# A change to a kernel

A Trainium2 kernel in raw Bass. Each change is traced through the code before it is run; then its result is given, and at the end why.

## The inputs

From the reference program:

~~~python
kernel_name = 'mk_adj_preln_d4_adj_r2_ff6ac5'
~~~

The reference program's inputs, by name, type and shape:

~~~text
x: float32 [8, 1024, 128]
adj: int32 [1024, 1024]
L0_gnn_Wq: float32 [128, 128]
L0_gnn_bq: float32 [128]
L0_gnn_Wk: float32 [128, 128]
L0_gnn_bk: float32 [128]
L0_gnn_Wv: float32 [128, 128]
L0_gnn_bv: float32 [128]
L0_gnn_Wo: float32 [128, 128]
L0_gnn_bo: float32 [128]
L0_gnn_gamma: float32 [128]
L0_gnn_beta: float32 [128]
L1_gnn_W: float32 [128, 128]
L1_gnn_a: float32 [256, 1]
L2_gnn_W: float32 [128, 128]
L2_gnn_a: float32 [256, 1]
L3_gnn_mlp1_w: float32 [128, 256]
L3_gnn_mlp1_b: float32 [256]
L3_gnn_mlp2_w: float32 [256, 128]
L3_gnn_mlp2_b: float32 [128]
L3_gnn_W_fc: float32 [256, 256]
L3_gnn_a_fc: float32 [512, 1]
L3_gnn_W_hand: float32 [128, 128]
L3_gnn_a_hand: float32 [256, 1]
~~~

## The kernel

This version passes the check below. Parts that the changes do not touch are left out, as marked.

~~~python
import math
from contextlib import ExitStack
import concourse.bass as bass
from concourse import mybir
F32 = mybir.dt.float32
F32R = mybir.dt.float32r
BF16 = mybir.dt.bfloat16
I32 = mybir.dt.int32
ALU = mybir.AluOpType
ACT = mybir.ActivationFunctionType
AX_X = mybir.AxisListType.X
P = 128
# ... lines 13 to 16 left out
def nth(b, per, k):
    return b * per + k
# ... lines 19 to 37 left out
def pipelined(eng, batches, step, lead):
    looped = batches - lead
    assert looped % 2 == 0 and looped >= 2
    with eng.Fori(0, looped // 2) as pair:
        for s in (0, 1):
            step(pair * 2 + s, s, pair, lead)
    for b in range(looped, batches):
        step(b, b % 2, b // 2, batches - 1 - b)
def masks_phase(nc, adj, clip_high, edge_bias, ident, NT, N):
    with ExitStack() as ctx:
        ph = Phase(nc, ctx, "high" if clip_high is not None else "bias")
# ... lines 49 to 95 left out
                for c in range(NT):
                    dve.wait_ge(turn_done, c + 1)
                    dve.tensor_scalar(clip_high[:, c, :], turned[:, c % 2, 0:N], CLIP_HI - CLIP_LO, CLIP_LO, ALU.mult,
                                      ALU.add).then_inc(high_made, 1)
class Norm:
    def __init__(self, ph, NT, F, buffers=2):
        self.ph, self.NT, self.F = ph, NT, F
        self.x = ph.sb("ln_x", [P, buffers, NT, F])
        self.stats = ph.sb("ln_stats", [P, NT, 6])
        self.mv = ph.sb("ln_mean_var", [P, NT, 2])
        self.var_eps = ph.sb("ln_var_eps", [P, NT])
        self.rstd = ph.sb("ln_rstd", [P, NT])
        self.minus_half = ph.sb("ln_minus_half", [P, NT])
        self.nmr = ph.sb("ln_minus_mean_rstd", [P, NT])
        self.y = ph.sb("ln_y", [P, NT, F])
        self.x_here = [ph.sem(f"x_here{i}") for i in range(buffers)]
        self.stats_made = ph.sem("ln_stats_made")
        self.mv_made = ph.sem("ln_mv_made")
        self.eps_added = ph.sem("ln_eps_added")
        self.rstd_made = ph.sem("ln_rstd_made")
        self.const_made = ph.sem("ln_const_made")
        self.nmr_made = ph.sem("ln_nmr_made")
        self.y_made = ph.sem("ln_y_made")
    def vector(self, dve, b, s, turn):
        self.statistics(dve, b, s, turn)
        self.scale(dve, b, s)
    def statistics(self, dve, b, s, turn):
        NT = self.NT
        dve.wait_ge(self.x_here[s], nth(turn, 16, 16))
        for t in range(NT):
            dve.bn_stats(self.stats[:, t, :], self.x[:, s, t, :]).then_inc(self.stats_made, 1)
        self.ph.wait_apart(dve, self.stats_made, nth(b, NT, NT))
        for t in range(NT):
            dve.bn_aggr(self.mv[:, t, :], self.stats[:, t, :]).then_inc(self.mv_made, 1)
        dve.wait_ge(self.mv_made, nth(b, NT, NT))
        dve.tensor_scalar(self.var_eps[:], self.mv[:, :, 1], LN_EPS, None, ALU.add).then_inc(self.eps_added, 1)
    def scale(self, dve, b, s):
        NT = self.NT
        dve.wait_ge(self.rstd_made, nth(b, 1, 1))
        for t in range(NT):
            dve.tensor_scalar(self.y[:, t, :], self.x[:, s, t, :], self.mv[:, t, 0:1], self.rstd[:, t:t + 1],
                              ALU.subtract, ALU.mult).then_inc(self.y_made, 1)
    def minus_mean(self, dve, b):
# ... lines 139 to 144 stand in the diff
    def gpsimd(self, pool, b):
        pool.wait_ge(self.eps_added, nth(b, 1, 1))
        pool.tensor_tensor(self.rstd[:], self.var_eps[:], self.minus_half[:], ALU.pow).then_inc(self.rstd_made, 1)
def gat_phase(nc, tag, B, N, F, edge_bias, ident, W, a, x_in, x_out, kind, resid=None, hT_in=None):
    NT = N // P
    HB = NT // 2
    FE = F + 1
    normed = kind != "hand"
    TB = NT
    with ExitStack() as ctx:
        ph = Phase(nc, ctx, tag)
        wa = ph.sb("wa", [P, FE + P])
        w_in = ph.sb("w_in", [P, F])
        wT = ph.sb("wT", [P, F])
        a_in = ph.sb("a_in", [F, 2])
        wa2 = ph.sb("wa2", [P, 1])
        ln = Norm(ph, NT, F, buffers=1)
        x = ph.sb("x", [P, 2, NT, F])
        x_here = [ph.sem("x_again0"), ph.sem("x_again1")]
        if not normed:
            rs = ph.sb("rs", [P, 2, NT, F])
            rs_here = [ph.sem("rs_here0"), ph.sem("rs_here1")]
            hT_here = ph.sem("hT_here")
        hT = ph.sb("hT", [P, N])
        H = ph.sb("H", [P, 2, NT, FE])
        s2row = ph.sb("s2row", [P, N])
        s2row4 = ph.sb("s2row4", [P, N])
        y = ph.sb("y", [P, NT, N])
        u = ph.sb("u", [P, NT])
        s1m4 = ph.sb("s1m4", [P, NT])
        z = ph.sb("z", [P, NT])
        mx = ph.sb("mx", [P, NT])
        shift = ph.sb("shift", [P, NT])
        t_buf = ph.sb("t_buf", [P, TB, N])
        pr = ph.sb("pr", [P, NT, N])
        den = ph.sb("den", [P, 2, NT])
        rden = ph.sb("rden", [P, NT])
        prT = ph.sb("prT", [P, 2, NT, P])
        v = ph.sb("v", [P, 2, HB, F])
        vneg = ph.sb("vneg", [P, 2, HB, F])
        vexp = ph.sb("vexp", [P, 2, HB, F])
        res = ph.sb("res", [P, 2, HB, F])
        minus1 = ph.sb("minus1", [P, 1])
        minus1_made = ph.sem("minus1_made")
        work = ph.ps("work", [P, 2, 512])
        turned = ph.ps("turned", [P, 2, N])
        acc = ph.ps("acc", [P, 2, HB, F])
        w_here = ph.sem("w_here")
        w_turned = ph.sem("w_turned")
        wT_made = ph.sem("wT_made")
        wa_done = ph.sem("wa_done")
        wa_copied = ph.sem("wa_copied")
        wext_made = ph.sem("wext_made")
        work_full = ph.sem("work_full")
        hT_made = ph.sem("hT_made")
        s2_made = ph.sem("s2_made")
        H_made = ph.sem("H_made")
        y_max = ph.sem("y_max")
        s1m4_made = ph.sem("s1m4_made")
        z_made = ph.sem("z_made")
        mx_made = ph.sem("mx_made")
        shift_made = ph.sem("shift_made")
        t_made = ph.sem("t_made")
        pr_made = ph.sem("pr_made")
        turn_done = ph.sem("turn_done")
        prT_made = ph.sem("prT_made")
        weighed = ph.sem("weighed")
        rden_made = ph.sem("rden_made")
        v_made = ph.sem("v_made")
        vneg_made = ph.sem("vneg_made")
        vexp_made = ph.sem("vexp_made")
        vexp2_made = ph.sem("vexp2_made")
        sum_made = ph.sem("sum_made")
        sum2_made = ph.sem("sum2_made")
        res_made = ph.sem("res_made")
        stored = [ph.sem("stored0"), ph.sem("stored1")]
        block = ctx.enter_context(nc.Block())
        JOBS = 5 if normed else 4
        H_JOBS = [(0, 3), (3, 3), (6, 2)]
# ... lines 224 to 230 stand in the diff
            for k in range(2):
                sp.dma_start(a_in[:, k:k + 1], a[k * F:(k + 1) * F, :]).then_inc(w_here, 16)
            def load(b, s):
                sp.dma_start(x[:, s, :, :], rows(x_in, b)).then_inc(x_here[s], 16)
                if not normed:
                    sp.dma_start(rs[:, s, :, :], rows(resid, b)).then_inc(rs_here[s], 16)
            def load_input(b):
                first = isinstance(b, int) and b == 0
                if normed:
                    if not first:
                        ph.wait_apart(sp, ln.y_made, nth(b, NT, 0))
                    sp.dma_start(ln.x[:, 0, :, :], rows(x_in, b)).then_inc(ln.x_here[0], 16)
                else:
                    if not first:
                        ph.wait_apart(sp, work_full, nth(b, JOBS, 0))
                    sp.dma_start(hT[:], hT_in[b]).then_inc(hT_here, 16)
            load_input(0)
            load(0, 0)
            load_input(1)
# ... lines 250 to 259 stand in the diff
            pipelined(sp, B, step, 4)
            for k in range(2):
                sp.wait_ge(stored[k], 16 * B + 16)
        @block.gpsimd
        def _(pool):
            pool.sem_inc(weighed, 2)
            pool.sem_inc(prT_made, 2)
            pool.sem_inc(v_made, NT)
            pool.sem_inc(rden_made, 1)
            for k in range(2):
                pool.sem_inc(stored[k], 16)
            if kind == "hand":
                pool.memset(minus1[:], -1.0).then_inc(minus1_made, 1)
            if normed:
# ... lines 274 to 283 stand in the diff
            dve.wait_ge(w_turned, 1)
            dve.tensor_copy(wT[:], work[:, 0, 0:F]).then_inc(wT_made, 1)
            dve.tensor_copy(wa[:, 0:F], w_in[:]).then_inc(wext_made, 1)
            dve.wait_ge(wa_done, 1)
            dve.tensor_copy(wa2[:], work[:, 1, 1:2]).then_inc(wa_copied, 1)
            dve.tensor_copy(wa[:, F:FE], work[:, 1, 0:1]).then_inc(wext_made, 1)
            dve.wait_ge(wa_copied, 1)
            dve.tensor_copy(wa[:, FE:FE + P], wa2[:].broadcast_to([P, P])).then_inc(wext_made, 1)
            def maxima(b, t0, t1):
                if t0 == 0 and (not isinstance(b, int) or b > 0):
                    dve.wait_ge(t_made, nth(b, NT, 0))
                if t0 == 0:
                    ph.wait_apart(dve, s2_made, nth(b, 2, 2))
                for t in range(t0, t1):
                    dve.tensor_tensor_reduce(y[:, t, :], s2row[:], edge_bias[:, t, :], 1.0, -3.0e38, ALU.add,
                                             ALU.max, u[:, t:t + 1]).then_inc(y_max, 1)
            def shifts(b, s):
                dve.wait_ge(H_made, nth(b, 3, 3))
                if not isinstance(b, int) or b > 0:
                    dve.wait_ge(t_made, nth(b, NT, 0))
                s1 = H[:, s, :, F]
                dve.tensor_scalar(s1m4[:], s1, -4.0, None, ALU.mult).then_inc(s1m4_made, 1)
                dve.wait_ge(y_max, nth(b, NT, NT))
                dve.tensor_tensor(z[:], s1, u[:], ALU.add).then_inc(z_made, 1)
                dve.wait_ge(z_made, nth(b, 1, 1))
                dve.scalar_tensor_tensor(out=mx[:], in0=z[:], scalar=SLOPE, in1=z[:], op0=ALU.mult,
                                         op1=ALU.max).then_inc(mx_made, 1)
                dve.wait_ge(mx_made, nth(b, 1, 1))
                if not isinstance(b, int) or b > 0:
                    dve.wait_ge(pr_made, nth(b, NT, 0))
                dve.tensor_tensor(shift[:], s1, mx[:], ALU.subtract).then_inc(shift_made, 1)
                dve.wait_ge(s1m4_made, nth(b, 1, 1))
            def t_tile(b, t):
                if not isinstance(b, int) or b > 0 or t >= TB:
                    dve.wait_ge(pr_made, nth(b, NT, t + 1 - TB))
                dve.scalar_tensor_tensor(out=t_buf[:, t % TB, :], in0=s2row4[:], scalar=s1m4[:, t:t + 1],
                                         in1=y[:, t, :], op0=ALU.max, op1=ALU.add).then_inc(t_made, 1)
            def divide(b, s, k):
                if k == 0:
                    dve.wait_ge(pr_made, nth(b, NT, NT))
                    dve.reciprocal(rden[:], den[:, s, :]).then_inc(rden_made, 1)
                    dve.wait_ge(rden_made, nth(b, 1, 1) + 1)
                dve.wait_ge(weighed, nth(b, NT, (k + 1) * HB) + 2)
                dve.wait_ge(stored[k], nth(b, 16, 16))
                for q in range(HB):
                    t = k * HB + q
                    dve.tensor_scalar(v[:, k, q, :], acc[:, k, q, :], rden[:, t:t + 1], None,
                                      ALU.mult).then_inc(v_made, 1)
                dve.wait_ge(v_made, nth(b, NT, (k + 1) * HB) + NT)
                if kind != "plain":
                    dve.tensor_scalar(vneg[:, k, :, :], v[:, k, :, :], 0.0, None, ALU.min).then_inc(vneg_made, 1)
            def post(b, s, half, k):
                xs = x[:, s, k * HB:(k + 1) * HB, :]
                if k == 0:
                    dve.wait_ge(x_here[s], nth(half, 16, 16))
                if kind == "plain":
                    dve.tensor_tensor(res[:, k, :, :], v[:, k, :, :], xs, ALU.add).then_inc(res_made, 1)
                    return
                dve.wait_ge(vexp_made, nth(b, 2, k + 1))
                dve.scalar_tensor_tensor(out=v[:, k, :, :], in0=v[:, k, :, :], scalar=0.0, in1=vexp[:, k, :, :],
                                         op0=ALU.max, op1=ALU.add).then_inc(sum_made, 1)
                dve.wait_ge(sum_made, nth(b, 2, k + 1))
                if kind == "elu":
                    dve.scalar_tensor_tensor(out=res[:, k, :, :], in0=v[:, k, :, :], scalar=-1.0, in1=xs,
                                             op0=ALU.add, op1=ALU.add).then_inc(res_made, 1)
                    return
                if k == 0:
                    dve.wait_ge(rs_here[s], nth(half, 16, 16))
                dve.scalar_tensor_tensor(out=vneg[:, k, :, :], in0=v[:, k, :, :], scalar=-1.0,
                                         in1=rs[:, s, k * HB:(k + 1) * HB, :], op0=ALU.add,
                                         op1=ALU.add).then_inc(sum2_made, 1)
# ... lines 355 to 369 stand in the diff
                t_tile(0, t)
            maxima(1, 0, NT)
# ... lines 372 to 405 stand in the diff
                    act.wait_ge(t_made, nth(b, NT, 0))
                act.activation(s2row[:], whole, ACT.Copy).then_inc(s2_made, 1)
                act.activation(s2row4[:], whole, ACT.Copy, scale=4.0).then_inc(s2_made, 1)
            def take_H(b, s):
                for i, (t0, n) in enumerate(H_JOBS):
                    act.wait_ge(work_full, nth(b, JOBS, JOBS - 2 + i))
                    act.activation(H[:, s, t0:t0 + n, :],
                                   work[:, i % 2, 0:n * FE].rearrange("p (t f) -> p t f", t=n),
                                   ACT.Copy).then_inc(H_made, 1)
            def exps(b, s, t):
                act.wait_ge(t_made, nth(b, NT, t + 1))
                if t == 0:
                    act.wait_ge(shift_made, nth(b, 1, 1))
                    if not isinstance(b, int) or b > 0:
                        act.wait_ge(rden_made, nth(b, 1, 0))
                if not isinstance(b, int) or b > 0:
                    act.wait_ge(turn_done, nth(b, NT, t + 1 - NT))
                act.activation(pr[:, t, :], t_buf[:, t % TB, :], ACT.Exp, bias=shift[:, t:t + 1], scale=SLOPE,
                               accum_out=den[:, s, t:t + 1]).then_inc(pr_made, 1)
            def evac(b, t):
                act.wait_ge(turn_done, nth(b, NT, t + 1))
                act.wait_ge(weighed, nth(b, NT, t + 1))
                act.activation(prT[:, t % 2, :, :].rearrange("p a n -> p (a n)"), turned[:, t % 2, :],
                               ACT.Copy).then_inc(prT_made, 1)
            def vexp_half(b, k):
                if kind == "plain":
                    return
                act.wait_ge(vneg_made, nth(b, 2, k + 1))
                act.activation(vexp[:, k, :, :], vneg[:, k, :, :], ACT.Exp).then_inc(
                    vexp_made if kind == "elu" else vexp2_made, 1)
                if kind == "hand":
                    act.wait_ge(vexp2_made, nth(b, 2, k + 1))
                    act.activation(vexp[:, k, :, :], vexp[:, k, :, :], ACT.Exp, bias=minus1[:]).then_inc(vexp_made, 1)
# ... lines 439 to 449 stand in the diff
            evac(0, 0)
            evac(0, 1)
            def step(b, s, pair, left):
                for what in ORDER.split():
                    n = int(what[1:] or 0)
                    if what[0] == "e":
                        evac(b, n)
                    elif what[0] == "n" and left >= 1:
                        evac(b + 1, n)
                    elif what[0] == "v":
# ... lines 460 to 465 stand in the diff
                        take_s2(b + 2)
                    elif what == "H" and left >= 2:
                        take_H(b + 2, s)
            pipelined(act, B, step, 2)
        @block.tensor
        def _(pe):
            pe.wait_ge(w_here, 48)
            pe.transpose(work[:, 0, 0:P], w_in[:], ident[:]).then_inc(w_turned, 1)
            pe.wait_ge(wT_made, 1)
            pe.matmul(work[:, 1, 0:2], wT[:], a_in[:], start=True, stop=True).then_inc(wa_done, 1)
            pe.wait_ge(wext_made, 3)
            def turn_y(b):
                if normed:
                    pe.wait_ge(ln.y_made, nth(b, NT, NT))
                    if not isinstance(b, int) or b > 0:
                        pe.wait_ge(H_made, nth(b, 3, 0))
                    for t in range(NT):
                        last = pe.transpose(work[:, t // 4, (t % 4) * P:(t % 4 + 1) * P], ln.y[:, t, :], ident[:])
                    last.then_inc(work_full, 1)
            def s2_product(b):
                if normed:
                    pe.wait_ge(hT_made, nth(b, 1, 1))
                else:
                    pe.wait_ge(hT_here, nth(b, 16, 16))
                    if not isinstance(b, int) or b > 0:
                        pe.wait_ge(H_made, nth(b, 3, 0))
                for k in range(2):
                    last = pe.matmul(work[:, k, :], wa[:, FE:FE + P], hT[:, k * 512:(k + 1) * 512], start=True,
                                     stop=True)
                last.then_inc(work_full, 1)
            def H_products(b):
                for i, (t0, n) in enumerate(H_JOBS):
                    if i == 0:
                        pe.wait_ge(s2_made, nth(b, 2, 2))
                    if i == 2:
                        pe.wait_ge(H_made, nth(b, 3, 1))
                    for t in range(t0, t0 + n):
                        last = pe.matmul(work[:, i % 2, (t - t0) * FE:(t - t0 + 1) * FE], hT[:, t * P:(t + 1) * P],
                                         wa[:, 0:FE], start=True, stop=True)
                    last.then_inc(work_full, 1)
            def turn(b, t):
                pe.wait_ge(pr_made, nth(b, NT, t + 1))
                pe.wait_ge(prT_made, nth(b, NT, t + 1))
                for j in range(NT):
                    last = pe.transpose(turned[:, t % 2, j * P:(j + 1) * P], pr[:, t, j * P:(j + 1) * P], ident[:])
                last.then_inc(turn_done, 1)
            def weigh(b, s, t):
                k, q = t // HB, t % HB
                pe.wait_ge(prT_made, nth(b, NT, t + 1) + 2)
                if q == 0:
                    pe.wait_ge(v_made, nth(b, NT, (k + 1) * HB))
                for j in range(NT):
                    last = pe.matmul(acc[:, k, q, :], prT[:, t % 2, j, :], H[:, s, j, 0:F], start=(j == 0),
                                     stop=(j == NT - 1))
                last.then_inc(weighed, 1)
            for b in range(2):
                turn_y(b)
                s2_product(b)
                H_products(b)
            def step(b, s, pair, left):
                turn(b, 0)
                for t in range(NT):
                    if t + 1 < NT:
                        turn(b, t + 1)
                    if left >= 2 and t == 3:
                        turn_y(b + 2)
                    if left >= 2 and t == 4:
                        s2_product(b + 2)
                    weigh(b, s, t)
                if left >= 2:
                    H_products(b + 2)
            pipelined(pe, B, step, 2)
def fc_phase(nc, tag, B, N, F, ident, mlp1_w, mlp1_b, W, a, mlp2_w, mlp2_b, x_in, hT_out, h_out):
    NT = N // P
    HB = NT // 2
    W2 = 2 * F
    with ExitStack() as ctx:
        ph = Phase(nc, ctx, tag)
        ln = Norm(ph, NT, F)
        w1 = ph.sb("w1", [P, W2])
        b1 = ph.sb("b1", [P, 2])
        w_in = ph.sb("w_in", [P, 2, W2])
        wT = ph.sb("wT", [P, 2, W2])
        a_in = ph.sb("a_in", [P, 2, 2])
        wx = ph.sb("wx", [P, 2, W2 + 1])
        wa1 = ph.sb("wa1", [P, 2, 1])
        wa1_wide = ph.sb("wa1_wide", [P, 2, P])
        w2 = ph.sb("w2", [P, 2, F])
        b2 = ph.sb("b2", [P, 1])
        minus1 = ph.sb("minus1", [P, 1])
        hT = ph.sb("hT", [P, N])
        o1T = ph.sb("o1T", [P, 2, 2, N])
        H = ph.sb("H", [P, 2, NT, W2 + 2])
        f2max = ph.sb("f2max", [P, 1])
        G = ph.sb("G", [P, 1])
        mG8 = ph.sb("mG8", [P, 1])
        mG2 = ph.sb("mG2", [P, 1])
        E = ph.sb("E", [P, NT])
        D = ph.sb("D", [P, NT])
        F_raw = ph.sb("F_raw", [P, N])
        F_row = ph.sb("F_row", [P, N])
        prT = ph.sb("prT", [P, 2, NT, N])
        rden = ph.sb("rden", [P, NT])
        v = ph.sb("v", [P, 2, HB, W2])
        vexp = ph.sb("vexp", [P, 2, HB, W2])
        g = ph.sb("g", [P, 2, HB, W2])
        g2T = ph.sb("g2T", [P, 2, N])
        o2T = ph.sb("o2T", [P, 2, 512])
        o2 = ph.sb("o2", [P, 2, HB, F])
        work = ph.ps("work", [P, 2, 512])
        acc = ph.ps("acc", [P, 2, 512])
        gT_ps = ph.ps("gT_ps", [P, 2, 512])
        m2_ps = ph.ps("m2_ps", [P, 512])
        nat_ps = ph.ps("nat_ps", [P, HB, F])
# ... lines 580 to 586 left out
        work_full = ph.sem("work_full")
        hT_made = ph.sem("hT_made")
# ... lines 589 to 613 left out
        JOBS = 8
# ... lines 615 to 618 left out
        def _(sp):
# ... lines 620 to 632 left out
            sp.wait_ge(ln.y_made, nth(0, NT, NT))
            load(2, 0)
            def step(b, s, pair, left):
                if left >= 3:
                    ph.wait_apart(sp, ln.y_made, nth(b + 1, NT, NT))
# ... lines 638 to 643 left out
            pipelined(sp, B, step, 4)
            for k in range(2):
                sp.wait_ge(o2T_stored[k], 16 * B + 16)
                sp.wait_ge(o2_stored[k], 16 * B + 16)
        @block.gpsimd
        def _(pool):
# ... lines 650 to 654 left out
            for s_ in range(2):
                pool.memset(H[:, s_, :, W2 + 1:W2 + 2], 1.0).then_inc(ones_made, 1)
# ... lines 657 to 663 left out
            def step(b, s, pair, left):
                if left >= 2:
                    ln.gpsimd(pool, b + 2)
                if left >= 1:
                    reduce_G(b + 1)
            pipelined(pool, B, step, 2)
        @block.vector
        def _(dve):
# ... lines 672 to 683 left out
            def norm(b, s):
                if not isinstance(b, int) or b > 0:
                    dve.wait_ge(work_full, nth(b, JOBS, 1 - JOBS))
                ln.scale(dve, b, s)
            def top_f2(b, s):
                dve.wait_ge(H_made, nth(b, 4, 4))
                if not isinstance(b, int) or b > 0:
                    dve.wait_ge(G_made, nth(b, 1, 0))
                dve.tensor_reduce(f2max[:], H[:, s, :, 0], AX_X, ALU.max).then_inc(f2max_made, 1)
            def minus_G(b):
                dve.wait_ge(G_made, nth(b, 1, 1))
                if not isinstance(b, int) or b > 0:
# ... lines 696 to 698 left out
            def cut_F(b):
                dve.wait_ge(F_made, nth(b, 1, 1))
                if not isinstance(b, int) or b > 0:
# ... lines 702 to 729 left out
            for b in range(2):
                ln.statistics(dve, b, b, 0)
                norm(b, b)
# ... lines 733 to 738 left out
            def step(b, s, pair, left):
                more, n, o = left >= 1, b + 1, 1 - s
                divide(b, 2)
                if left >= 2:
                    ln.statistics(dve, b + 2, s, pair + 1)
                divide(b, 3)
                negative(b, 0)
                if left >= 2:
                    norm(b + 2, s)
# ... lines 748 to 768 left out
            pipelined(dve, B, step, 2)
        @block.scalar
        def _(act):
            two = lambda ap: ap.rearrange("p a n -> p (a n)")
            def take_hT(b):
                act.wait_ge(work_full, nth(b, JOBS, 1))
                act.activation(hT[:], two(work[:]), ACT.Relu).then_inc(hT_made, 1)
            def take_o1(b, s, c):
                act.wait_ge(work_full, nth(b, JOBS, 2 + c))
                if c == 0 and (not isinstance(b, int) or b > 0):
                    act.wait_ge(g2T_made, nth(b, 2, 0))
                act.activation(o1T[:, s, c, :], two(work[:]), ACT.Relu, bias=b1[:, c:c + 1]).then_inc(o1_made, 1)
            def take_H(b, s, i):
                act.wait_ge(work_full, nth(b, JOBS, 4 + i))
                act.activation(H[:, s, 2 * i:2 * i + 2, 0:W2 + 1], work[:, :, 0:W2 + 1], ACT.Copy).then_inc(H_made, 1)
            def exp_f2(b, s):
                act.wait_ge(mG_made, nth(b, 2, 2))
                if not isinstance(b, int) or b > 0:
                    act.wait_ge(prT_made, nth(b, NT, 0))
                act.activation(E[:], H[:, s, :, 0], ACT.Exp, bias=mG8[:], scale=1.0 - SLOPE).then_inc(ED_made, 1)
                act.activation(D[:], H[:, s, :, 0], ACT.Exp, bias=mG2[:], scale=SLOPE).then_inc(ED_made, 1)
            def exp_f1(b):
                act.wait_ge(work_full, nth(b, JOBS, 8))
                if not isinstance(b, int) or b > 0:
                    act.wait_ge(F_cut, nth(b, 1, 0))
                act.activation(F_raw[:], two(work[:]), ACT.Exp, bias=mG8[:], scale=-(1.0 - SLOPE)).then_inc(F_made, 1)
            def elu_exps(b, k):
# ... lines 796 to 798 left out
                act.activation(vexp[:, k, :, :], vexp[:, k, :, :], ACT.Exp, bias=minus1[:]).then_inc(exp2_made, 1)
            def take_o2T(b, k):
# ... lines 801 to 803 left out
                act.activation(o2T[:, k, :], m2_ps[:], ACT.Relu, bias=b2[:]).then_inc(o2T_made, 1)
            def take_o2(b, k):
                act.wait_ge(nat_done, nth(b, 2, k + 1) + 2)
                act.wait_ge(o2_stored[k], nth(b, 16, 16))
                act.activation(o2[:, k, :, :], nat_ps[:], ACT.Copy).then_inc(o2_made, 1)
            act.wait_ge(w_here, 16 * 10)
            act.wait_ge(ones_made, 3)
            take_hT(0)
# ... lines 812 to 817 left out
            take_hT(1)
            take_o1(1, 1, 0)
            def step(b, s, pair, left):
                more, n, o = left >= 1, b + 1, 1 - s
# ... lines 822 to 835 left out
                if left >= 2:
                    take_hT(b + 2)
                take_o2(b, 1)
                if left >= 2:
                    take_o1(b + 2, s, 0)
            pipelined(act, B, step, 2)
        @block.tensor
        def _(pe):
# ... lines 844 to 857 left out
            def job(b, s, n):
                if n == 0:
                    pe.wait_ge(ln.y_made, nth(b, NT, NT))
                    if not isinstance(b, int) or b > 0:
# ... lines 862 to 864 left out
                elif n in (1, 2):
                    pe.wait_ge(hT_made, nth(b, 1, 1))
# ... lines 867 to 869 left out
                    for k in range(2):
                        last = pe.matmul(work[:, k, :], w1[:, c * P:(c + 1) * P], hT[:, k * 512:(k + 1) * 512],
                                         start=True, stop=True)
                elif n < 7:
# ... lines 874 to 889 left out
                last.then_inc(work_full, 1)
            def weigh(b, s, t, half):
                if half == 0:
                    pe.wait_ge(v_made, nth(b, NT, t + 1))
                for j in range(half * HB, (half + 1) * HB):
                    if t == 0:
                        pe.wait_ge(prT_made, nth(b, NT, j + 1))
                    last = pe.matmul(acc[:, t % 2, 0:W2 + 1], prT[:, s, j, t * P:(t + 1) * P],
                                     H[:, s, j, 1:W2 + 2], start=(j == 0), stop=(j == NT - 1))
# ... lines 899 to 920 left out
            for n in range(JOBS):
# ... lines 922 to 927 left out
            def step(b, s, pair, left):
                more = left >= 1
                for i in range(2 * (NT - 2)):
                    weigh(b, s, 2 + i // 2, i % 2)
                    if more and i + 2 < JOBS:
# ... lines 933 to 947 left out
                if left >= 2:
                    job(b + 2, s, 0)
                turn_o2(b, 1)
                if left >= 2:
                    job(b + 2, s, 1)
            pipelined(pe, B, step, 2)
class Jobs:
# ... lines 955 to 960 left out
    def __init__(self, B):
        self.B = B
    def does(self, b):
        if not isinstance(b, int):
            return True, True, True
        return b + 1 < self.B, 1 <= b <= self.B, b >= 2
# ... lines 967 to 974 left out
    def half_before(self, b):
        if isinstance(b, int) and (b <= 2 or b >= self.B - 1):
# ... lines 977 to 987 left out
def attention_phase(nc, tag, B, N, F, heads, clip_high, ident, Wq, bq, Wk, bk, Wv, bv, Wo, bo, gamma, beta, x_in,
                    h_scratch, x_out):
    NT = N // P
# ... lines 991 to 993 left out
    SCALE = 1.0 / math.sqrt(D)
    jobs = Jobs(B)
    with ExitStack() as ctx:
        ph = Phase(nc, ctx, tag)
        ln = Norm(ph, NT, F, buffers=1)
# ... lines 999 to 1004 left out
        hT = ph.sb("hT", [P, N])
# ... lines 1006 to 1015 left out
        rec = hT[:, 0:HALF]
# ... lines 1017 to 1037 left out
        work_full = ph.sem("work_full")
# ... lines 1039 to 1073 left out
        def run_slots(eng, slot):
            for b in range(2):
                slot(b, b % 2, *jobs.does(b))
            with eng.Fori(0, (B - 4) // 2) as pair:
                for s in range(2):
                    slot(pair * 2 + (2 + s), s, True, True, True)
            for b in range(B - 2, B + 2):
                slot(b, b % 2, *jobs.does(b))
        def ahead(b):
            return not isinstance(b, int) or b + 2 < B
        def later(b, least=1):
            return not isinstance(b, int) or b >= least
        @block.sync
        def _(sp):
            def load(b):
                sp.dma_start(ln.x[:, 0, :, :], rows(x_in, b)).then_inc(ln.x_here[0], 16)
            def store_h(b):
                ph.wait_apart(sp, ln.y_made, nth(b, NT, NT))
# ... lines 1092 to 1130 left out
            sp.wait_ge(stored, 16 * B)
# ... lines 1132 to 1179 left out
        def _(dve):
# ... lines 1181 to 1202 left out
            def do_job(job, b, s):
# ... lines 1204 to 1216 left out
                dve.wait_ge(work_full, jobs.count(b, job))
# ... lines 1218 to 1220 left out
                elif kind == "R":
# ... lines 1222 to 1247 left out
            ln.statistics(dve, 0, 0, 0)
            ln.minus_mean(dve, 0)
            for u in range(16):
                for j in jobs.at(-1, u):
                    do_job(j, -1, 1)
            ln.statistics(dve, 1, 0, 1)
            clip(0, 0, 0)
            clip(0, 0, 1)
            ln.minus_mean(dve, 1)
            def slot(b, s, prep, finish, late):
                for u in range(UN):
                    if u <= 1 and finish:
                        reciprocals(b - 1, u)
                    if u == 4 and late:
                        z_minus_mean(b - 2)
                    for j in jobs.at(b, u):
                        do_job(j, b, s)
                    if isinstance(b, int) and b >= B:
                        pass
                    elif u + 1 < UN:
                        clip(b, u + 1, 0)
                        clip(b, u + 1, 1)
                    elif prep:
                        clip(b + 1, 0, 0)
                        clip(b + 1, 0, 1)
                    for j in jobs.tail(b, u):
                        do_job(j, b, s)
                    if u == 13 and ahead(b):
                        ln.statistics(dve, b + 2, 0, b + 2)
                    if u == 15 and ahead(b):
                        ln.minus_mean(dve, b + 2)
                    if u == 2 and late:
                        z_statistics(b)
            run_slots(dve, slot)
        @block.scalar
        def _(act):
            def exps(b, u, p):
                act.wait_ge(qk_done, nth(b, 2 * UN, 2 * u + p + 1))
                if not isinstance(b, int) or b > 0 or u >= 2:
                    act.wait_ge(pv_done, nth(b, UN, u - 1))
                act.activation(wt[:, u % 2, 2 * p:2 * p + 2, :], scores[:, 2 * p:2 * p + 2, :], ACT.Exp,
                               scale=SCALE).then_inc(exp_made, 1)
            def take_ctx(b, s, u, slot_b):
                act.wait_ge(pv_done, nth(b, UN, u + 1))
                if u > 0 and jobs.does(b)[1]:
                    act.wait_ge(work_used[jobs.bank(b, ("R", u))], jobs.uses(b, ("R", u)))
                elif u == 0 and later(b, 2):
# ... lines 1295 to 1307 stand in the diff
                    act.activation(z[:, t, :], z[:, t, :], ACT.Identity, bias=z_nmr[:, t:t + 1],
                                   scale=z_rstd[:, t:t + 1]).then_inc(z_normed, 1)
            def do_job(job, b):
                kind, k = job
                if kind not in ("turn", "q", "k"):
                    return
                cols = slice(k * HALF, (k + 1) * HALF)
                bank = jobs.bank(b, job)
                act.wait_ge(work_full, jobs.count(b, job))
                if kind == "turn":
                    if k == 0 and later(b):
                        act.wait_ge(rec_split, nth(b, 1, 0))
                    act.activation(hT[:, cols], work[:, bank, :], ACT.Copy).then_inc(work_used[bank], 1)
                else:
                    n = 16 * 4 * heads
                    if kind == "k":
                        act.wait_ge(q_stacked, nth(b + 1, n, n))
                    elif not isinstance(b, int) or b >= 0:
                        act.wait_ge(k_stacked, nth(b + 1, n, 0))
                    act.activation(hi[:, cols], work[:, bank, :], ACT.Identity,
                                   bias=(bias_q if kind == "q" else bias_k)[:]).then_inc(hi_made, 1)
            act.wait_ge(w_here, 16 * WEIGHT_DMAS)
            normalise(0)
            for u in range(16):
                for j in jobs.at(-1, u):
                    do_job(j, -1)
            act.wait_ge(pick_rounded, 1)
            exps(0, 0, 0)
            exps(0, 0, 1)
            def slot(b, s, prep, finish, late):
                attend = not isinstance(b, int) or b < B
                for u in range(UN):
                    if attend and u >= 1:
                        take_ctx(b, s, u - 1, b)
                    if u == 0 and finish:
                        take_ctx(b - 1, 1 - s, UN - 1, b)
                        act.activation(rec, sums[:], ACT.Copy).then_inc(sums_out, 1)
                    for j in jobs.at(b, u):
                        do_job(j, b)
                    if attend and u + 1 < UN:
                        exps(b, u + 1, 0)
                        exps(b, u + 1, 1)
                    elif attend and prep:
                        exps(b + 1, 0, 0)
                        exps(b + 1, 0, 1)
                    if u == 0 and prep:
                        normalise(b + 1)
# ... lines 1355 to 1358 left out
        def _(pe):
# ... lines 1360 to 1364 left out
            def scores_of(b, s, u):
# ... lines 1366 to 1370 left out
                for p in range(2):
                    if not isinstance(b, int) or b > 0 or u > 0:
# ... lines 1373 to 1391 left out
            def do_job(job, b):
# ... lines 1393 to 1398 left out
                if kind == "turn":
                    if k == 0:
                        pe.wait_ge(ln.y_made, nth(b + 1, NT, NT))
                    for t in range(4):
                        last = pe.transpose(dst[:, t * P:(t + 1) * P], ln.y[:, 4 * k + t, :], ident[:])
                elif kind == "q" or kind == "k":
                    pe.wait_ge(work_used[jobs.bank(b, ("turn", k))], jobs.uses(b, ("turn", k)))
                    last = pe.matmul(dst, wT[:, 0 if kind == "q" else 1, :], hT[:, cols], start=True, stop=True)
                elif kind == "v":
                    for t in range(4):
                        last = pe.matmul(dst[:, t * P:(t + 1) * P], hT[:, (4 * k + t) * P:(4 * k + t + 1) * P],
                                         wT[:, 2, :], start=True, stop=True)
                elif kind == "R":
# ... lines 1412 to 1422 left out
                last.then_inc(work_full, 1)
# ... lines 1424 to 1429 left out
            def slot(b, s, prep, finish, late):
                attend = not isinstance(b, int) or b < B
                for u in range(UN):
# ... lines 1433 to 1436 left out
                    elif attend and prep:
# ... lines 1438 to 1443 left out
def program(nc, x, adj, L0, L1, L2, L3, out):
    B, N, F = x.shape
    NT = N // P
    x1 = nc.dram_tensor("x1", (B, N, F), F32).ap()
    x2 = nc.dram_tensor("x2", (B, N, F), F32).ap()
    x3 = nc.dram_tensor("x3", (B, N, F), F32).ap()
    h0 = nc.dram_tensor("h0", (B, N, F), F32).ap()
    o2 = nc.dram_tensor("o2", (B, N, F), F32).ap()
    o2T = nc.dram_tensor("o2T", (B, F, N), F32).ap()
    mlp1_w, mlp1_b, mlp2_w, mlp2_b, W_fc, a_fc, W_hand, a_hand = L3
    with ExitStack() as ctx:
        ident = ctx.enter_context(nc.sbuf_tensor("ident", [P, P], F32))
        with ExitStack() as first:
            clip_high = first.enter_context(nc.sbuf_tensor("clip_high", [P, NT, N], F32))
            masks_phase(nc, adj, clip_high, None, ident, NT, N)
            attention_phase(nc, "att", B, N, F, HEADS, clip_high, ident, *L0, x, h0, x1)
        edge_bias = ctx.enter_context(nc.sbuf_tensor("edge_bias", [P, NT, N], BF16))
        masks_phase(nc, adj, None, edge_bias, ident, NT, N)
        gat_phase(nc, "gat1", B, N, F, edge_bias, ident, *L1, x1, x2, "elu")
        gat_phase(nc, "gat2", B, N, F, edge_bias, ident, *L2, x2, x3, "plain")
        fc_phase(nc, "fc", B, N, F, ident, mlp1_w, mlp1_b, W_fc, a_fc, mlp2_w, mlp2_b, x3, o2T, o2)
        gat_phase(nc, "hand", B, N, F, edge_bias, ident, W_hand, a_hand, x3, out, "hand", o2, o2T)
# ... lines 1466 to 1486 left out
~~~

## The check

Each version is built for the chip and then run in the instruction-level simulator with its race detector on. The run must end, and the outputs must be finite and agree with the reference within bounds. A version can fail by a data race, a semaphore race, a deadlock, NaN or inf, wrong values, a read of memory that it has not written, or a refusal by the build. The simulator fills memory that was never written with NaN and refuses most reads of bytes that still belong to an earlier tile.

## Change 1, to the kernel above

~~~diff
--- before.py
+++ after.py
@@ -139,6 +139,11 @@
         dve.wait_ge(self.rstd_made, nth(b, 1, 1))
         dve.scalar_tensor_tensor(out=self.nmr[:], in0=self.mv[:, :, 0], scalar=-1.0, in1=self.rstd[:],
                                  op0=ALU.mult, op1=ALU.mult).then_inc(self.nmr_made, 1)
+    def relu(self, act, b, s):
+        act.wait_ge(self.nmr_made, nth(b, 1, 1))
+        for t in range(self.NT):
+            act.activation(self.y[:, t, :], self.x[:, s, t, :], ACT.Relu, bias=self.nmr[:, t:t + 1],
+                           scale=self.rstd[:, t:t + 1]).then_inc(self.y_made, 1)
     def gpsimd_consts(self, pool):
         pool.memset(self.minus_half[:], -0.5).then_inc(self.const_made, 1)
         pool.wait_ge(self.const_made, 1)
@@ -224,7 +229,7 @@
         NPOST = {"plain": 0, "elu": 1, "hand": 1}[kind]
         def rows(dram, b):
             return dram[b].rearrange("(t p) f -> p t f", p=P)
-        ORDER = "e2 x0 x1 e3 h x2 e4 s x3 v0 e5 x4 x5 e6 x6 e7 x7 H n0 n1 v1"
+        ORDER = "y e2 x0 x1 e3 h x2 e4 s x3 v0 e5 x4 x5 e6 x6 e7 x7 H n0 n1 v1"
         @block.sync
         def _(sp):
             sp.dma_start(w_in[:], W).then_inc(w_here, 16)
@@ -250,10 +255,12 @@
             load(1, 1)
             load_input(2)
             def step(b, s, pair, left):
+                if normed and left >= 3:
+                    load_input(b + 3)
                 for k in range(2):
                     ph.wait_apart(sp, res_made, nth(b, 2, k + 1))
                     sp.dma_start(rows(x_out, b)[:, k * HB:(k + 1) * HB, :], res[:, k, :, :]).then_inc(stored[k], 16)
-                    if k == 0 and left >= 3:
+                    if k == 0 and left >= 3 and not normed:
                         load_input(b + 3)
                 if left >= 2:
                     load(b + 2, s)
@@ -274,10 +281,11 @@
                 ln.gpsimd_consts(pool)
                 ln.gpsimd(pool, 0)
                 ln.gpsimd(pool, 1)
+                ln.gpsimd(pool, 2)
                 def step(b, s, pair, left):
-                    if left >= 2:
-                        ln.gpsimd(pool, b + 2)
-                pipelined(pool, B, step, 2)
+                    if left >= 3:
+                        ln.gpsimd(pool, b + 3)
+                pipelined(pool, B, step, 4)
         @block.vector
         def _(dve):
             dve.wait_ge(w_here, 48)
@@ -355,15 +363,10 @@
                 dve.wait_ge(sum2_made, nth(b, 2, k + 1))
                 dve.scalar_tensor_tensor(out=res[:, k, :, :], in0=vneg[:, k, :, :], scalar=0.0, in1=xs,
                                          op0=ALU.max, op1=ALU.add).then_inc(res_made, 1)
-            def norm(b):
-                if not isinstance(b, int) or b > 0:
-                    dve.wait_ge(work_full, nth(b, JOBS, 1 - JOBS))
-                ln.scale(dve, b, 0)
             if normed:
-                ln.statistics(dve, 0, 0, 0)
-                norm(0)
-                ln.statistics(dve, 1, 0, 1)
-                norm(1)
+                for b in range(3):
+                    ln.statistics(dve, b, 0, b)
+                    ln.minus_mean(dve, b)
             maxima(0, 0, NT)
             shifts(0, 0)
             for t in range(NT):
@@ -372,34 +375,37 @@
             shifts(1, 1)
             t_tile(1, 0)
             def step(b, s, pair, left):
-                if left >= 2 and normed:
-                    ln.statistics(dve, b + 2, 0, b + 2)
                 if left >= 1:
-                    for t in range(1, 3):
-                        t_tile(b + 1, t)
-                if left >= 2 and normed:
-                    norm(b + 2)
-                if left >= 1:
-                    for t in range(3, NT):
+                    for t in range(1, NT):
                         t_tile(b + 1, t)
                 divide(b, s, 0)
                 if left >= 2:
                     maxima(b + 2, 0, 3)
                 post(b, s, pair, 0)
+                if left >= 3 and normed:
+                    ln.statistics(dve, b + 3, 0, b + 3)
                 if left >= 2:
                     maxima(b + 2, 3, NT)
+                if left >= 3 and normed:
+                    ln.minus_mean(dve, b + 3)
+                if left >= 2:
                     shifts(b + 2, s)
                     t_tile(b + 2, 0)
                 divide(b, s, 1)
                 post(b, s, pair, 1)
-            pipelined(dve, B, step, 2)
+            pipelined(dve, B, step, 4)
         @block.scalar
         def _(act):
             whole = work[:].rearrange("p a n -> p (a n)")
+            def normalise(b):
+                if normed:
+                    if not isinstance(b, int) or b > 0:
+                        act.wait_ge(work_full, nth(b, JOBS, 1 - JOBS))
+                    ln.relu(act, b, 0)
             def take_hT(b):
                 if normed:
                     act.wait_ge(work_full, nth(b, JOBS, 1))
-                    act.activation(hT[:], whole, ACT.Relu).then_inc(hT_made, 1)
+                    act.activation(hT[:], whole, ACT.Copy).then_inc(hT_made, 1)
             def take_s2(b):
                 act.wait_ge(work_full, nth(b, JOBS, JOBS - 3))
                 if not isinstance(b, int) or b > 0:
@@ -439,11 +445,13 @@
             act.wait_ge(wext_made, 3)
             if kind == "hand":
                 act.wait_ge(minus1_made, 1)
+            normalise(0)
             take_hT(0)
             take_s2(0)
             take_H(0, 0)
             for t in range(NT):
                 exps(0, 0, t)
+            normalise(1)
             take_hT(1)
             take_s2(1)
             take_H(1, 1)
@@ -460,6 +468,8 @@
                         vexp_half(b, n)
                     elif what[0] == "x" and left >= 1:
                         exps(b + 1, 1 - s, n)
+                    elif what == "y" and left >= 2:
+                        normalise(b + 2)
                     elif what == "h" and left >= 2:
                         take_hT(b + 2)
                     elif what == "s" and left >= 2:
@@ -1295,13 +1305,10 @@
                     act.wait_ge(added, nth(b - 1, UN - 2, 0))
                 act.activation(unit(s, u), ctx_ps[:], ACT.Copy).then_inc(ctx_out, 1)
             def normalise(b):
-                act.wait_ge(ln.nmr_made, nth(b, 1, 1))
                 if later(b):
                     act.wait_ge(work_full, jobs.count(b - 2, ("turn", 1)))
                     act.wait_ge(h_stored, nth(b, 16, 0))
-                for t in range(NT):
-                    act.activation(ln.y[:, t, :], ln.x[:, 0, t, :], ACT.Relu, bias=ln.nmr[:, t:t + 1],
-                                   scale=ln.rstd[:, t:t + 1]).then_inc(ln.y_made, 1)
+                ln.relu(act, b, 0)
             def normalise_z(b):
                 act.wait_ge(z_nmr_made, nth(b, 1, 1))
                 for t in range(NT):
~~~

### Trace

1. The diff, hunk by hunk.
- `Norm.relu`: ACT waits `nmr_made`, reads `x`, `nmr` and `rstd`, writes `y`, and increments `y_made` NT times.
- `ORDER` gains a leading `y`.
- sync step: for normed kinds `load_input(b + 3)` moves to the front of the step (`ln.x`, `ln.x_here[0]`, wait on `ln.y_made`).
- gpsimd: `ln.gpsimd(pool, 2)` joins the prelude; the loop runs three ahead with lead 4 (`var_eps`, `rstd`, `rstd_made`).
- vector: `norm` is removed with its `work_full` wait. The prelude runs `statistics` and `minus_mean` for b = 0, 1, 2, the step does b + 3, and the lead is 4.
- scalar: new `normalise` with the `work_full` wait; `take_hT` uses Copy in place of Relu; the prelude gains `normalise(0)` and `normalise(1)`; the step gains case `y`.
- attention `normalise`: its body moves into `ln.relu`, and the wait on `nmr_made` comes after the other two waits.

2. Operands of `relu`. `self.y[:, t, :]` and `self.x[:, s, t, :]` are SBUF [P, F]; bias and scale are [P, 1] columns of `nmr` and `rstd`. The Trainium skill (ScalarE: Activation LUTs) gives func(scale * in + bias) with per-partition pointer operands, so the result is relu((x - mean) * rstd). Relu before a transpose equals Relu after it, so Copy in `take_hT` keeps the values. `nmr` is written by `minus_mean`, which the vector prelude and step now call. The operands are legal and the arithmetic is unchanged.

3. Is `ln.y` protected now that ACT writes it? `normalise(b)` waits `work_full` at `nth(b, JOBS, 1 - JOBS)`. For b = 1 with JOBS = 5 this is 1, the increment of the last transpose in `turn_y(0)`; for b = 2 it is 6, which is `turn_y(1)`. The removed vector wait had the same value and moves with the writer. `turn_y(b)` waits `ln.y_made` at NT(b + 1), which `relu` supplies. That protection holds.

4. Are the small buffers protected when statistics run further ahead? `bn_aggr` for b + 1 overwrites `mv`, and Pool overwrites `rstd`, both after `x_here[0]` reaches 16(b + 2). That load waits for `y_made` at NT(b + 1), reached when `relu(b)` has finished; `relu(b)` waited for `nmr_made`, and `minus_mean(b)` waited for `rstd_made`. So readers of `mv`, `var_eps`, `rstd` and `nmr` for b precede their overwriting for b + 1. The single buffer is safe precisely because everything is serial: load(b + 1) needs relu(b).

5. That chain raises a question: can three statistics be completed in the vector prelude at the point where they stand? With NT = 8 (N is 1024, since `work` is [P, 2, 512] and is copied whole into `hT` [P, N]), the sync queue issues:
- `load_input(0)`: no wait; `x_here[0]` goes to 16.
- `load_input(1)`: waits `ln.y_made` at `nth(1, 8, 0)` = 8; then 32.
- `load_input(2)`: waits `ln.y_made` at `nth(2, 8, 0)` = 16; then 48.

6. Vector prelude in order. After the weight copies: `statistics(0)` waits 16; `minus_mean(0)` waits `rstd_made` 1. `statistics(1)` waits 32; `minus_mean(1)` waits `rstd_made` 2. `statistics(2)` executes `dve.wait_ge(self.x_here[s], nth(turn, 16, 16))` with turn = 2, which is 48. Only after this loop come `maxima(0, 0, NT)`, `shifts(0, 0)` and the loop with `t_tile(0, t)`.

7. Scalar prelude in order. `normalise(0)` waits `nmr_made` 1, then brings `y_made` to 8. This releases `load_input(1)`, so vector passes `statistics(1)`, and Pool's `gpsimd(1)` and `minus_mean(1)` follow. Scalar continues with `take_hT(0)`, `take_s2(0)` and `take_H(0, 0)`. These need `work_full` 1, 2, 3, 4 and 5, which PE can supply from `turn_y(0)`, `s2_product(0)` and `H_products(0)`, with `s2_made` and `H_made` coming back from scalar. No blockage occurs here.

8. The next scalar lines are
`for t in range(NT):` / `exps(0, 0, t)` / `normalise(1)`.
`exps(0, 0, 0)` begins with `act.wait_ge(t_made, nth(b, NT, t + 1))`, value 1. `t_made` is incremented only by `t_tile`, on the vector queue. The first such instruction is `t_tile(0, 0)`, behind the prelude loop of step 6.

9. Closing the chain:
- Vector waits for `x_here[0]` = 48, which comes only from `load_input(2)`.
- Sync, in `load_input(2)`, waits for `y_made` = 16.
- `y_made` stands at 8. In this phase its only remaining producer is `relu`, because `ln.scale` is no longer called from `gat_phase`. The next increments are in `normalise(1)`.
- Scalar is at `exps(0, 0, 0)`, waiting for `t_made` = 1, with `normalise(1)` behind it.
- `t_tile(0, 0)` stands behind `statistics(2)` on vector.

This is a cycle of three queues. Each wait precedes the needed instruction in program order on its own engine.

10. Can anything break it? Gpsimd's `sem_inc` lines prime `weighed`, `prT_made`, `v_made`, `rden_made` and `stored`, and neither `y_made`, `x_here` nor `t_made`. `ln` is created with `buffers=1`, so no second slot exists. The body of `ph.wait_apart` is left out; its name and use are those of a wait, and the rest of the kernel relies on it as one. PE cannot help either: `turn_y(1)` waits `y_made` = 16. Pool's `gpsimd(2)` waits `eps_added` 3, behind the stuck `statistics(2)`. The earlier arrangement ran only two statistics in the prelude and wrote `y` on vector itself, so its statistics and `norm` calls, ahead of `t_tile(0, 0)`, did not depend on scalar passing the exps. The suspicion of step 5 is confirmed.

11. Remaining places. In the steady step `normalise(b + 2)` stands first on scalar, and vector's `statistics(b + 3)` follows t tiles 1..7 of b + 1, so the steady order has no analogous dependence on a later exps. Leads of 4 on vector and Pool match sync; for the last steps `left` is 3, 2, 1, 0, so the last input prepared is B - 1. `hand` skips all of the normed parts. In attention, moving the `nmr_made` wait behind two other waits on one queue changes no set of conditions before `relu`. `fc_phase` still uses `scale`, which remains.

12. Weighing: the arithmetic and buffer protection hold, but the first normed gat phase (`gat1`, "elu") stops in its prelude on every schedule, with vector at `x_here[0]` >= 48, sync at `y_made` >= 16 and scalar at `t_made` >= 1. The forecast is a deadlock, resting on no race and no numerical effect.

Verdict before the run: it deadlocks (chance of passing: 3 in 100).

### Result

The version deadlocked.

~~~text
DeadlockException: Deadlock detected!
simulate(): machine quiescent with 14 timeline(s) still parked — deadlock:
  Core 0: DVE waits for SP, SP waits for ACT, ACT waits for DVE.
  The program has branches, so an instruction said to be still to come may never run.
  Core 0: DVE is stuck at I-6795 (BNStats, kernel.py:126): gat1_x_here0 (Sem101) is 32 and must be >= 48. SP I-6589 (DMACopy, kernel.py:247) would add 16, but comes 1 instruction after I-6588, where SP is stuck; 3 more instructions would add to it.
  Core 0: SP is stuck at I-6588 (EventSe
~~~

## Trying a fix

Step 9 found this cycle: DVE's I-6795 is `statistics(2)`, with `gat1_x_here0` at 32 against 48; SP's I-6588, where the message is cut, guards I-6589, `load_input(2)`. The repair must put `normalise(1)` ahead of the `exps(0, 0, t)` loop, keeping three statistics ahead.

~~~diff
--- before.py
+++ after.py
@@ -450,7 +450,7 @@
             take_s2(0)
             take_H(0, 0)
+            normalise(1)
             for t in range(NT):
                 exps(0, 0, t)
-            normalise(1)
             take_hT(1)
             take_s2(1)
~~~

`normalise(1)` then needs only `nmr_made` 2 and `work_full` 1, neither behind an exp, so `y_made` reaches 16, `load_input(2)` runs and vector reaches `t_tile(0, 0)`. The transposes of `turn_y(0)` have ended before `ln.y` is overwritten. In the steps, `normalise(b + 2)` precedes the load for `statistics(b + 3)`, and needs nothing later on scalar. A race hidden behind the deadlock, or an effect of left-out lines, remains the smaller risk. Chance of passing: 90 in 100.

The patched version passed the check.

The pass confirms the cure of the deadlock in the simulator; the patched version was not run on a chip. "The repair must put `normalise(1)` ahead" is too strong: by the printed code, `statistics(2)` and `minus_mean(2)` behind the `t_tile(0, t)` loop would also break the cycle (not run). Nothing of the change is given up: the exps already needed `t_tile(0, 0)`, which stands behind `normalise(1)` through vector.

## Why change 1 failed

The rule that decides the case is that a wait cannot be met by an instruction queued, on its own engine, behind a wait that depends on it. That the changed prelude breaks it follows from the program order of the printed code and from the message. Before the change, `norm(1)` on vector waited only for `work_full` and `rstd_made`, neither of which needs an exp, so `ln.y` was filled before the first `t_tile`.

A chip would hang too: the Trainium skill's page on debugging hangs names an unsatisfiable set of semaphore waits as a cause.

The trace in hindsight. The forecast was right, and by the right cause; steps 5 to 9 decided it. The words of step 2 that the arithmetic is unchanged hold only up to rounding: a subtract and a multiply on vector became one multiply-add with `nmr` on scalar. Step 10 leans on the left-out body of `ph.wait_apart`; the message showing SP stuck just before its DMACopy supports that reading. The first run stopped in the prelude and did not reach the steady-step reasoning of step 11; the pass of the patched version agrees with it and with the buffer claims of steps 3 and 4.

To carry over. When a producer moves to another engine, or a queue is made to run further ahead, list the waits of each queue, its prologue included, in program order and check that no wait depends on an instruction queued behind a wait that depends on it.
